# A change to a kernel

A Trainium2 kernel in raw Bass. Each change is traced through the code before it is run; then its result is given, and at the end why.

## The inputs

From the reference program:

~~~python
kernel_name = 'mk_prb_d1_jaxref_r8_ff5d57'
_drawn_inputs = setup_inputs
def setup_inputs(seed: int=0):
    np.random.seed(seed)
    _w = jnp.asarray
    def _L0_attn_setup():
        import jax, jax.numpy as jnp
        import numpy as np
        N_HEAD = 16
        N_EMBD = 128
        CHUNK = 64
        ROPE_BASE = 10000.0
        def _rope_tables(head_dim, chunk_size, dtype):
            inv_freq = 1.0 / ROPE_BASE ** (jnp.arange(0, head_dim, 2, dtype=jnp.float32) / head_dim)
            t = jnp.arange(chunk_size, dtype=jnp.float32)
            freqs = jnp.outer(t, inv_freq)
            return (jnp.cos(freqs).astype(dtype), jnp.sin(freqs).astype(dtype))
        def _apply_rope(x, cos, sin):
            d = x.shape[-1] // 2
            x1, x2 = (x[..., :d], x[..., d:])
            c = cos[None, None, :, None, :]
            s = sin[None, None, :, None, :]
            return jnp.concatenate([x1 * c + x2 * s, -x1 * s + x2 * c], axis=-1)
        key = jax.random.key(seed)
        k1, k2, k3 = jax.random.split(key, 3)
        B, T, C = (4, 512, N_EMBD)
        x = jax.random.normal(k1, (B, T, C), dtype=jnp.float32)
        w_attn = jax.random.normal(k2, (3 * C, C), dtype=jnp.float32) / np.sqrt(C)
        w_proj = jax.random.normal(k3, (C, C), dtype=jnp.float32) / np.sqrt(C)
        return {'x': x, 'w_attn': w_attn, 'w_proj': w_proj}
    _L0_attn_in = _L0_attn_setup()
    def _L0_ffn_setup():
        import jax, jax.numpy as jnp
        import numpy as np
        from jax import lax
        D = 128
        E = 8
        F = 512
        TOP_K = 2
        key = jax.random.key(seed)
        ks = jax.random.split(key, 8)
        s = 0.02
        return {'x': jax.random.normal(ks[0], (4, 256, D), dtype=jnp.float32), 'gate_w': jax.random.normal(ks[1], (D, E), dtype=jnp.float32) * s, 'gate_b': jnp.zeros((E,), dtype=jnp.float32), 'w1': jax.random.normal(ks[2], (E, D, F), dtype=jnp.float32) * s, 'b1': jnp.zeros((E, F), dtype=jnp.float32), 'w2': jax.random.normal(ks[3], (E, F, D), dtype=jnp.float32) * s, 'b2': jnp.zeros((E, D), dtype=jnp.float32)}
    _L0_ffn_in = _L0_ffn_setup()
    _d = {'L0_attn_x': _L0_attn_in['x'], 'L0_attn_w_attn': _L0_attn_in['w_attn'], 'L0_attn_w_proj': _L0_attn_in['w_proj'], 'L0_ffn_gate_w': _L0_ffn_in['gate_w'], 'L0_ffn_gate_b': _L0_ffn_in['gate_b'], 'L0_ffn_w1': _L0_ffn_in['w1'], 'L0_ffn_b1': _L0_ffn_in['b1'], 'L0_ffn_w2': _L0_ffn_in['w2'], 'L0_ffn_b2': _L0_ffn_in['b2']}
    _x0 = _d['L0_attn_x']
    _d['L0_attn_x'] = jax.random.normal(jax.random.fold_in(jax.random.key(seed), 1), (2, 2048, 128), dtype=_x0.dtype)
    del _x0
    return _d
def setup_inputs(seed=0):
    import zlib
    import numpy as np
    out = dict(_drawn_inputs(seed))
    spreads = {'L0_ffn_gate_b': (0.0, 0.1), 'L0_ffn_b1': (0.0, 0.492), 'L0_ffn_b2': (0.0, 0.1)}
    factors = {}
    for name, (base, spread) in spreads.items():
        noise = np.random.default_rng([zlib.crc32(name.encode()), seed]).standard_normal(out[name].shape)
        drawn = base * np.exp(spread * noise) if base else spread * noise
        out[name] = jnp.asarray(drawn.astype(out[name].dtype))
    for name, factor in factors.items():
        out[name] = (out[name] * factor).astype(out[name].dtype)
    return out
~~~

## The kernel

This version passes the check below. Parts that the changes do not touch are left out, as marked.

~~~python
from contextlib import ExitStack
import numpy as np
import concourse.bass as bass
from concourse import mybir
F32 = mybir.dt.float32
I32 = mybir.dt.int32
ALU = mybir.AluOpType
ACT = mybir.ActivationFunctionType
AX = mybir.AxisListType
P = 128
BATCH, SEQ, C = 2, 2048, 128
TOKENS = BATCH * SEQ
TILES = TOKENS // P
HALF = TILES // 2
HEADS, CHUNK = 16, 64
HD = C // HEADS
NJ, NG = 4, 4
GRP = NJ * HD
DIAG = 2 * GRP + HD
SWAP = [i // HD * HD + (i + HD // 2) % HD for i in range(GRP)]
SCALE = 1.0 / float(np.sqrt(HD))
ROPE_BASE = 10000.0
EPS = 1e-5
E, F, TOP_K = 8, 512, 2
FC = F // P
SLOT_TILES = TOKENS * TOP_K // P + E
SLOTS = SLOT_TILES * P
FAR = -3.0e38
K_ID, K_COS, K_SIN, K_MASK = 0, P, P + CHUNK, P + 2 * CHUNK
K_TRI = K_MASK + NJ
K_ONE = K_TRI + P
K_E8 = K_ONE + P
K_STEP = K_E8 + E
K_START = K_STEP + TILES
K_ALL = K_START + SLOT_TILES
W_B1, W_2, W_B2 = F, F + FC, F + FC + FC * C
W_ALL = W_B2 + C
# ... lines 38 to 54 left out
def build(nc, x, w_attn, w_proj, gate_w, gate_b, w1, b1, w2, b2, consts, out):
    with ExitStack() as ctx:
        def sb(name, shape, dt=F32):
            return ctx.enter_context(nc.sbuf_tensor("sb_" + name, shape, dt))
        def sem(name):
            return ctx.enter_context(nc.semaphore(name))
        xg_dram = nc.dram_tensor("slot_rows", [SLOTS, C], F32).ap()
        yg_dram = nc.dram_tensor("slot_results", [SLOTS, C], F32).ap()
        kc = sb("consts", [P, K_ALL])
        acc = sb("acc", [P, TILES, C])
# ... lines 65 to 87 left out
        both = sb("both", [P, E, TILES])
# ... lines 89 to 102 left out
        wt = sb("wt", [P, 2, TILES])
# ... lines 104 to 113 left out
        sm = sb("sm", [P, NJ * NG])
        rc = sb("rc", [P, NJ * NG])
        rexp = sb("rexp", [P, NG, NJ, HD])
        rT = sb("rT", [P, P])
        yT = sb("yT", [P, 2, P])
# ... lines 119 to 122 left out
        ys = sb("ys", [P, 4, P])
        got = [xn, sb("got", [P, TILES, C])]
        qk_ps = ctx.enter_context(nc.psum_tensor("qk_ps", [P, 4, P], F32))
        v_ps = ctx.enter_context(nc.psum_tensor("v_ps", [P, 4, P], F32))
        s_ps = ctx.enter_context(nc.psum_tensor("s_ps", [P, NJ * NG, CHUNK], F32))
        t_ps = ctx.enter_context(nc.psum_tensor("t_ps", [P, 8, P], F32))
        y_ps = ctx.enter_context(nc.psum_tensor("y_ps", [P, 4, P], F32))
        m_ps = ctx.enter_context(nc.psum_tensor("m_ps", [P, 4, P], F32))
        x_in = [sem(f"x_in{i}") for i in range(4)]
        consts_in, wraw_in, gate_in, wall_in = sem("consts_in"), sem("wraw_in"), sem("gate_in"), sem("wall_in")
        fills, wgate_ready, wT_done, wT_copied, table_ready = (
            sem("fills"), sem("wgate_ready"), sem("wT_done"), sem("wT_copied"), sem("table_ready"))
        stats_done, mv_done, power_ready, var_ready, rstd_ready, mshift_ready = (
            sem("stats_done"), sem("mv_done"), sem("power_ready"), sem("var_ready"), sem("rstd_ready"),
            sem("mshift_ready"))
        xn_ready, xnT_done, xnT_ready, lg_done, lg_ready = (
            sem("xn_ready"), sem("xnT_done"), sem("xnT_ready"), sem("lg_done"), sem("lg_ready"))
        route, counted, gap_ready, gap_exp, pos_ready, wt_ready, eid_ready = (
            sem("route"), sem("counted"), sem("gap_ready"), sem("gap_exp"), sem("pos_ready"), sem("wt_ready"),
            sem("eid_ready"))
        zeroed, scattered = sem("zeroed"), sem("scattered")
        qk_done, sines_done, prod_done, sw_done, rot_done, qm_ready, kz_ready, xv_ready = (
            sem("qk_done"), sem("sines_done"), sem("prod_done"), sem("sw_done"), sem("rot_done"), sem("qm_ready"), sem("kz_ready"), sem("xv_ready"))
        v_done, vbd_ready, s_done, max_done, sub_done, exp_done = (
            sem("v_done"), sem("vbd_ready"), sem("s_done"), sem("max_done"), sem("sub_done"), sem("exp_done"))
        sum_done, rc_done, rexp_ready, rT_done, rT_ready = (
            sem("sum_done"), sem("rc_done"), sem("rexp_ready"), sem("rT_done"), sem("rT_ready"))
        t_done, pT_ready, y_done, yT_ready, o_done, acc_done = (
            sem("t_done"), sem("pT_ready"), sem("y_done"), sem("yT_ready"), sem("o_done"), sem("acc_done"))
        xs_in = [sem(f"xs_in{b}") for b in range(2)]
        xsT_done, xsT_ready, wl_ready = sem("xsT_done"), sem("xsT_ready"), sem("wl_ready")
        h_done, hT_ready, yy_done, ys_ready = (
            sem("h_done"), sem("hT_ready"), sem("yy_done"), sem("ys_ready"))
        ys_out = [sem(f"ys_out{b}") for b in range(2)]
        gathered = [sem(f"gathered{b}") for b in range(2)]
        part_done, tile_done, out_done = sem("part_done"), sem("tile_done"), sem("out_done")
        lg_ps = y_ps[:, :, :].rearrange("p a c -> p (a c)")
        XPART = TILES // 4
        PAIR = 16 * 2 * TOP_K
        def at(n, k):
            return isinstance(n, int) and n == k
        def steady(eng, step, first, end, unroll):
            assert (end - first) % unroll == 0
            with eng.Fori(0, (end - first) // unroll, 1) as i:
                for b in range(unroll):
                    step(i * unroll + (first + b), (first + b) % RING, lambda s: True)
        def tail(step, end, first, count):
            for n in range(first, first + count):
                step(n, n % RING, lambda s, n=n: n - s < end)
        def everything(eng, attention, experts, second_attention, between):
            for k in range(HEAD):
                attention(k, k % RING, lambda s: k - s >= 0)
                between(k)
            steady(eng, attention, HEAD, HALF, 2)
            for k in range(LAG):
                tail(attention, HALF, HALF + k, 1)
                experts(k, k % RING, lambda s: k - s >= 0)
            for k in range(LAG, EXPERTS_HEAD):
                experts(k, k % RING, lambda s: True)
            steady(eng, experts, EXPERTS_HEAD, SLOT_TILES - RING, RING)
            tail(experts, SLOT_TILES, SLOT_TILES - RING, RING)
            for k in range(EXPERTS_LAG):
                tail(experts, SLOT_TILES, SLOT_TILES + k, 1)
                second_attention(HALF + k, (HALF + k) % RING, lambda s: k - s >= 0)
            for k in range(EXPERTS_LAG, HEAD):
                second_attention(HALF + k, (HALF + k) % RING, lambda s: k - s >= 0)
            steady(eng, second_attention, HALF + HEAD, TILES, 2)
            tail(second_attention, TILES, TILES, LAG)
        def wait_from(eng, semaphore, value):
            if not isinstance(value, int) or value > 0:
                eng.wait_ge(semaphore, value)
        RING = 4
        LAG, EXPERTS_LAG = 4, 2
        HEAD, EXPERTS_HEAD = 6, 8
        block = ctx.enter_context(nc.Block())
        @block.sync
        def _(sp):
            x_t = x.rearrange("b (t p) c -> p (b t) c", p=P)
            out_t = out.rearrange("b (t p) c -> p (b t) c", p=P)
            def load_x(i):
                sp.dma_start(acc[:, i * XPART:(i + 1) * XPART, :], x_t[:, i * XPART:(i + 1) * XPART, :]).then_inc(x_in[i], 16)
            load_x(0)
            sp.dma_start(kc[:, :], consts).then_inc(consts_in, 16)
            load_x(1)
            load_x(2)
            sp.wait_ge(wgate_ready, 1)
            sp.dma_start(wgate[:, 0:E], gate_w).then_inc(gate_in, 16)
            sp.dma_start(gbias[:, :], gate_b.rearrange("(a e) -> a e", a=1).partition_broadcast(P)
                         .rearrange("p a e -> p (a e)")).then_inc(gate_in, 16)
            load_x(3)
            sp.dma_start(raw[:, 0:3, :], w_attn.rearrange("(s o) c -> o s c", s=3)).then_inc(wraw_in, 16)
            sp.dma_start(raw[:, 3, :], w_proj).then_inc(wraw_in, 16)
            sp.dma_start(raw[0:E * FC, 4, :], b1.rearrange("e (f p) -> (e f) p", p=P)).then_inc(wraw_in, 16)
            sp.wait_ge(fills, 1)
            sp.dma_start(xg_dram.rearrange("(t p) c -> p t c", p=P),
                         zeros[:, :].rearrange("p (a c) -> p a c", a=1).to_broadcast([P, SLOT_TILES, C])).then_inc(zeroed, 16)
            sp.dma_start(wall[:, :, 0:F], w1.rearrange("e c f -> c e f")).then_inc(wall_in, 16)
            for e in range(E):
                sp.dma_start(wall[:, e, W_2:W_B2].rearrange("p (k d) -> p k d", k=FC),
                             w2[e].rearrange("(k p) d -> p k d", p=P)).then_inc(wall_in, 16)
            sp.dma_start(wall[:, :, W_B2:W_ALL], b2.rearrange("(a e) d -> a e d", a=1).partition_broadcast(P)
                         .rearrange("p a e d -> p (a e) d")).then_inc(wall_in, 16)
            xg_t = xg_dram.rearrange("(t p) c -> p t c", p=P)
            yg_t = yg_dram.rearrange("(t p) c -> p t c", p=P)
            def load_slots(m, b):
                sp.dma_start(xs[:, 2 * b:2 * b + 2, :], xg_t[:, bass.ds(m * 2, 2), :]).then_inc(xs_in[b], 16)
            def store_slots(m, b):
                sp.wait_ge(ys_ready, m * 2 + 2)
                sp.dma_start(yg_t[:, bass.ds(m * 2, 2), :], ys[:, 2 * b:2 * b + 2, :]).then_inc(ys_out[b], 16)
            sp.wait_ge(scattered, 16 * TOP_K * TILES)
            for m in range(2):
                load_slots(m, m)
            with sp.Fori(0, SLOT_TILES // 4 - 1, 1) as i:
                for b in range(2):
                    sp.wait_ge(xsT_done, i * 4 + (2 * b + 2))
                    load_slots(i * 2 + (b + 2), b)
                    store_slots(i * 2 + b, b)
            for m in range(SLOT_TILES // 2 - 2, SLOT_TILES // 2):
                store_slots(m, m % 2)
            with sp.Fori(0, TILES // 2, 1) as i:
                sp.wait_ge(tile_done, i * 2 + 2)
                sp.dma_start(out_t[:, bass.ds(i * 2, 2), :], acc[:, bass.ds(i * 2, 2), :]).then_inc(out_done, 16)
            sp.wait_ge(out_done, 16 * (TILES // 2))
        @block.gpsimd
        def _(pool):
            pool.memset(power[:, :], -0.5).then_inc(power_ready, 1)
            pool.wait_ge(power_ready, 1)
            for i in range(4):
                ts = slice(i * XPART, (i + 1) * XPART)
                pool.wait_ge(var_ready, i + 1)
                pool.tensor_tensor(rstd[:, ts], var[:, ts], power[:, ts], ALU.pow).then_inc(rstd_ready, 1)
                pool.wait_ge(rstd_ready, i + 1)
                pool.tensor_tensor(mshift[:, ts], nmean[:, ts], rstd[:, ts], ALU.mult).then_inc(mshift_ready, 1)
            pool.wait_ge(pos_ready, 1)
            pool.wait_ge(zeroed, 16)
            pool.wait_ge(xn_ready, TILES)
            for t in range(TILES):
                for k in range(TOP_K):
                    pool.indirect_dma_start(xg_dram, bass.IndirectOffsetOnAxis(ap=pos[:, k, t:t + 1], axis=0),
                                            xn[:, t, :], None).then_inc(scattered, 16)
            for b in range(2):
                pool.wait_ge(ys_out[b], 16 * (SLOT_TILES // 4))
            pool.wait_ge(scattered, 16 * TOP_K * TILES)
            for t in range(TILES):
                m = t // 2
                if t % 2 == 0 and m >= 2:
                    pool.wait_ge(gathered[m % 2], PAIR * (m // 2))
                for k in range(TOP_K):
                    pool.indirect_dma_start(got[k][:, t, :], None, yg_dram,
                                            bass.IndirectOffsetOnAxis(ap=pos[:, k, t:t + 1], axis=0)).then_inc(gathered[m % 2], 16)
        @block.tensor
        def _(pe):
# ... lines 275 to 292 left out
            for s in range(4):
                pe.transpose(s_ps[:, 2 * s:2 * s + 2, :], raw[:, s, :], ident)
            pe.transpose(m_ps[:, 0, 0:E * FC], raw[0:E * FC, 4, :], kc[0:E * FC, K_ID:K_ID + E * FC]).then_inc(wT_done, 1)
            def route_counts(k):
                if k == 2:
                    pe.wait_ge(route, ROUTE_BOTH)
                    pe.matmul(y_ps[:, 0:2, :], kc[:, K_TRI:K_TRI + P], both[:, :, :], start=True, stop=True)
                    pe.matmul(y_ps[:, 2:4, :], kc[:, K_ONE:K_ONE + P], both[:, :, :], start=True, stop=True).then_inc(counted, 1)
                    pe.wait_ge(route, ROUTE_READ)
            def attention(n, b, has):
                b, a = b % 2, 1 - b % 2
                if has(0):
                    wait_from(pe, prod_done, n)
                    for s in range(2):
                        mm = pe.matmul(qk_ps[:, s, :], wqk[:, s, :], xnT[:, bass.ds(n * P, P)], start=True, stop=True)
                    mm.then_inc(qk_done, 1)
                if has(1):
                    pe.wait_ge(qm_ready, n)
                    pe.wait_ge(kz_ready, n)
                    wait_from(pe, sub_done, n - 1)
                    for c in range(2):
                        cs = slice(CHUNK * c, CHUNK * (c + 1))
                        for j in range(NJ):
                            mm = pe.matmul(s_ps[cs, NG * j:NG * (j + 1), :], qm[:, a, j, cs], kz[:, a, :, cs],
                                           start=True, stop=True)
                    mm.then_inc(s_done, 1)
                if has(2):
                    pe.wait_ge(xv_ready, n - 1)
                    wait_from(pe, vbd_ready, n - 2)
                    for c in range(2):
                        mm = pe.matmul(v_ps[:, c, :], xv[:, b, c, :, :].rearrange("p r t -> p (r t)"), wv[:, :],
                                       start=True, stop=True)
                    mm.then_inc(v_done, 1)
                    pe.wait_ge(exp_done, n - 1)
                    wait_from(pe, pT_ready, n - 2)
                    for s in range(8):
                        mm = pe.transpose(t_ps[:, s, :], pr[:, b, 2 * s:2 * s + 2, :].rearrange("p h k -> p (h k)"), ident)
                    mm.then_inc(t_done, 1)
                if has(3):
                    pe.wait_ge(rexp_ready, n - 2)
                    wait_from(pe, rT_ready, n - 3)
                    wait_from(pe, acc_done, n - 4)
                    pe.transpose(m_ps[:, 0, :], rexp[:, :, :, :].rearrange("p g j d -> p (g j d)"), ident).then_inc(rT_done, 1)
                    pe.wait_ge(pT_ready, n - 2)
                    pe.wait_ge(vbd_ready, n - 2)
                    wait_from(pe, yT_ready, n - 3)
                    for g in range(2):
                        for c in range(2):
                            for j in range(NJ):
                                mm = pe.matmul(y_ps[CHUNK * g:CHUNK * (g + 1), c, :], vbd[:, a, c, g, 2 * GRP * j:2 * GRP * (j + 1)],
                                               pT[:, a, 2 * j + g, :], start=(j == 0), stop=(j == NJ - 1))
                    mm.then_inc(y_done, 1)
                if has(4):
                    pe.wait_ge(yT_ready, n - 3)
                    pe.wait_ge(rT_ready, n - 2 if has(3) else n - 3)
                    if not has(3):
                        pe.wait_ge(acc_done, n - 4)
                    pe.matmul(m_ps[:, 1, :], yT[:, b, :], wp[:, :], start=True, stop=True).then_inc(o_done, 1)
            def experts(n, b, has):
                u, b, a = b, b % 2, 1 - b % 2
                if has(0):
                    pe.wait_ge(xs_in[u // 2], (n - u) * 4 + 16)
                    wait_from(pe, xsT_ready, n)
                    pe.transpose(qk_ps[:, 0, :], xs[:, u, :], ident).then_inc(xsT_done, 1)
                if has(1):
                    pe.wait_ge(xsT_ready, n)
                    pe.wait_ge(wl_ready, n)
                    wait_from(pe, hT_ready, n - 2)
                    for f in range(FC):
                        mm = pe.matmul(s_ps[:, 8 * a + 2 * f:8 * a + 2 * f + 2, :], wl[:, (u - 1) % RING, f * P:(f + 1) * P], xsT[:, a, :],
                                       start=True, stop=True)
                    mm.then_inc(h_done, 1)
                if has(2):
                    pe.wait_ge(hT_ready, n - 1)
                    wait_from(pe, ys_ready, n - 2)
                    for f in range(FC):
                        mm = pe.matmul(v_ps[:, 0, :], hT[:, b, f, :], wl[:, (u - 2) % RING, W_2 + f * C:W_2 + (f + 1) * C],
                                       start=(f == 0), stop=(f == FC - 1))
                    mm.then_inc(yy_done, 1)
            def first_attention(n, b, has):
                if at(n, 0):
                    pe.wait_ge(wT_copied, WT_COPIES)
                attention(n, b, has)
            def experts_between(n, b, has):
                if at(n, 0):
                    pe.wait_ge(prod_done, HALF)
                if at(n, 1):
                    pe.wait_ge(sub_done, HALF)
                if at(n, 2):
                    pe.wait_ge(vbd_ready, HALF)
                experts(n, b, has)
            def second_attention(n, b, has):
                if at(n, HALF):
                    pe.wait_ge(xsT_ready, SLOT_TILES)
                if at(n, HALF + 1):
                    pe.wait_ge(hT_ready, SLOT_TILES)
                if at(n, HALF + 2):
                    pe.wait_ge(ys_ready, SLOT_TILES)
                attention(n, b, has)
            everything(pe, first_attention, experts_between, second_attention, route_counts)
        @block.scalar
        def _(act):
            for t in range(TILES):
                act.wait_ge(mshift_ready, t // XPART + 1)
                act.activation(xn[:, t, :], acc[:, t, :], ACT.Identity, bias=mshift[:, t:t + 1],
                               scale=rstd[:, t:t + 1]).then_inc(xn_ready, 1)
            act.wait_ge(wT_done, 1)
            for s, to in enumerate((wqk[:, 0, :], wqk[:, 1, :], wv[:, :], wp[:, :])):
                act.copy(to.rearrange("p (a c) -> p a c", a=2), s_ps[:, 2 * s:2 * s + 2, :]).then_inc(wT_copied, 1)
            act.copy(wall[:, :, W_B1:W_2], m_ps[:, 0, 0:E * FC].rearrange("p (e f) -> p e f", e=E)).then_inc(wT_copied, 1)
            def route_exp(k):
                if k == 3:
                    act.wait_ge(gap_ready, 1)
                    act.activation(den[:, :], gap[:, :], ACT.Exp).then_inc(gap_exp, 1)
            def attention(n, b, has):
                b, a = b % 2, 1 - b % 2
                if has(0):
                    act.wait_ge(rot_done, n + 1)
                    wait_from(act, s_done, n - 1)
                    for g in range(NG):
                        gs = slice(GRP * g, GRP * (g + 1))
                        ins = act.copy(kz[gs, b, g, :], rot[gs, 1, :])
                    ins.then_inc(kz_ready, 1)
                    for j in range(NJ):
                        ins = act.activation(qm[:, b, j, :], rot[:, 0, :], ACT.Copy, scale=kc[:, K_MASK + j:K_MASK + j + 1])
                    ins.then_inc(qm_ready, 1)
                if has(3):
                    act.wait_ge(rT_done, n - 2)
                    wait_from(act, yT_ready, n - 3)
                    act.copy(rT[:, :], m_ps[:, 0, :]).then_inc(rT_ready, 1)
                if has(1):
                    wait_from(act, v_done, n - 2)
                    act.copy(xv[:, a, :, :, :],
                             xnT[:, bass.ds((n - 1) * P, P)].rearrange("p (c r t) -> p c r t", c=2, r=1)
                             .to_broadcast([P, 2, 2, CHUNK])).then_inc(xv_ready, 1)
                if has(2):
                    act.wait_ge(v_done, n - 1)
                    wait_from(act, y_done, n - 3)
                    for c in range(2):
                        for r in range(2):
                            rs = slice(CHUNK * r, CHUNK * (r + 1))
                            src = v_ps[rs, c, :].rearrange("p (g r j d) -> p j g r d", g=2, r=2, j=NJ)[:, :, :, r, :]
                            dst = vbd[rs, b, c, :, :].rearrange("p g (j w) -> p j g w", j=NJ)[:, :, :, GRP * r:GRP * r + HD]
                            ins = act.copy(dst, src)
                    ins.then_inc(vbd_ready, 1)
                    act.wait_ge(t_done, n - 1)
                    wait_from(act, y_done, n - 3)
                    act.copy(pT[:, b, :, :], t_ps[:, :, :]).then_inc(pT_ready, 1)
                if has(1):
                    act.wait_ge(sub_done, n)
                    act.activation(pr[:, a, :, :], pr[:, a, :, :], ACT.Exp, scale=SCALE).then_inc(exp_done, 1)
            def experts(n, b, has):
                u, b, a = b, b % 2, 1 - b % 2
                if has(1):
                    act.wait_ge(h_done, n)
                    wait_from(act, yy_done, n - 2)
                    for f in range(FC):
                        ins = act.activation(hT[:, a, f, :], s_ps[:, 8 * a + 2 * f:8 * a + 2 * f + 2, :].rearrange("p a c -> p (a c)"),
                                             ACT.Gelu, bias=wl[:, (u - 1) % RING, W_B1 + f:W_B1 + f + 1])
                    ins.then_inc(hT_ready, 1)
            act.wait_ge(fills, 3)
            everything(act, attention, experts, attention, route_exp)
        @block.vector
        def _(dve):
            dve.memset(wgate[:, :], 0.0).then_inc(wgate_ready, 1)
            dve.memset(zeros[:, :], 0.0).then_inc(fills, 1)
            dve.memset(kz[:, :, :, :], 0.0).then_inc(fills, 1)
            dve.memset(vbd[:, :, :, :, :], 0.0).then_inc(fills, 1)
            def row_stats(i):
                ts = slice(i * XPART, (i + 1) * XPART)
                dve.wait_ge(x_in[i], 16)
                for t in range(i * XPART, (i + 1) * XPART):
                    dve.bn_stats(stats[:, t, :], acc[:, t, :]).then_inc(stats_done, 1)
                for t in range(i * XPART, (i + 1) * XPART):
                    dve.wait_ge(stats_done, t + 1)
                    dve.bn_aggr(mv[:, t, :], stats[:, t, :]).then_inc(mv_done, 1)
                dve.wait_ge(mv_done, (i + 1) * XPART)
                dve.tensor_scalar(nmean[:, ts], mv[:, ts, 0], -1.0, None, ALU.mult)
                dve.tensor_scalar(var[:, ts], mv[:, ts, 1], EPS, None, ALU.add).then_inc(var_ready, 1)
            def keep_transposes(g):
                dve.wait_ge(xnT_done, g + 1)
                dve.tensor_copy(xnT[:, 4 * g * P:4 * (g + 1) * P].rearrange("p (u t) -> p u t", u=4),
                                t_ps[:, 4 * (g % 2):4 * (g % 2) + 4, :]).then_inc(xnT_ready, 1)
            for i in range(6):
                if i < 4:
                    row_stats(i)
                if i == 1:
                    dve.wait_ge(consts_in, 16)
                    for f in range(2):
                        for c in range(2):
                            src = kc[:, K_COS + f * CHUNK:K_COS + (f + 1) * CHUNK].rearrange("p (a t) -> p a t", a=1)
                            dve.tensor_copy(table[:, 2 * f:2 * f + 2, c * CHUNK:(c + 1) * CHUNK],
                                            src.to_broadcast([P, 2, CHUNK])).then_inc(table_ready, 1)
                if i >= 2:
                    keep_transposes(2 * i - 4)
# ... lines 488 to 490 left out
            dve.tensor_tensor(lg[:, :, :], lg_ps[:, 0:TILES * E].rearrange("p (t e) -> p t e", e=E),
                              gbias[:, :].rearrange("p (a e) -> p a e", a=1).to_broadcast([P, TILES, E]),
                              ALU.add).then_inc(lg_ready, 1)
            dve.wait_ge(lg_ready, 1)
            steps = [0]
            def then_route(ins):
                ins.then_inc(route, 1)
                steps[0] += 1
                dve.wait_ge(route, steps[0])
            def over_e(v):
                return v.rearrange("p (t a) -> p t a", a=1).to_broadcast([P, TILES, E])
            e8 = kc[:, K_E8:K_E8 + E].rearrange("p (a e) -> p a e", a=1).to_broadcast([P, TILES, E])
            def choose(k):
# ... lines 504 to 511 left out
                else:
                    then_route(dve.tensor_tensor(both[:, :, :].rearrange("p e t -> p t e"), hot[:, 0, :, :], hot[:, 1, :, :], ALU.add))
                    assert steps[0] == ROUTE_BOTH
                    dve.tensor_tensor(gap[:, :], best[:, 1, :], best[:, 0, :], ALU.subtract).then_inc(gap_ready, 1)
            total = y_ps[:, 2:4, :].rearrange("p a c -> p (a c)")
            run_e = run[:, :].rearrange("p (e t) -> p e t", e=E)
            def count_pairs():
                dve.wait_ge(counted, 1)
                then_route(dve.tensor_copy(place[:, :, :].rearrange("p e t -> p (e t)"), total))
                then_route(dve.tensor_tensor_scan(run[:, :], kc[:, K_ONE:K_ONE + 1].to_broadcast([P, E * TILES]),
                                                  place[:, :, :].rearrange("p e t -> p (e t)"), 0.0, ALU.mult, ALU.add))
                then_route(dve.tensor_tensor(place[:, :, :], run_e, place[:, :, :], ALU.subtract))
                then_route(dve.tensor_tensor(place[:, :, :].rearrange("p e t -> p (e t)"), place[:, :, :].rearrange("p e t -> p (e t)"),
                                             y_ps[:, 0:2, :].rearrange("p a c -> p (a c)"), ALU.add))
                assert steps[0] == ROUTE_READ
# ... lines 527 to 539 left out
            def find_places():
                then_route(dve.tensor_tensor(place[:, :, :], place[:, :, :],
                                             shift[:, :].rearrange("p (e a) -> p e a", a=1).to_broadcast([P, E, TILES]), ALU.add))
                for k in range(2):
                    then_route(dve.tensor_tensor(work[:, :, :], hot[:, k, :, :], place[:, :, :].rearrange("p e t -> p t e"), ALU.mult))
                    then_route(dve.tensor_reduce(posf[:, k, :], work[:, :, :], AX.X, ALU.add))
                dve.tensor_copy(pos[:, :, :], posf[:, :, :]).then_inc(pos_ready, 1)
            def tiles_and_weights():
                then_route(dve.tensor_tensor(late[:, :, :],
                                             kc[0:1, K_START:K_START + SLOT_TILES].rearrange("p (t a) -> p t a", a=1).to_broadcast([1, SLOT_TILES, E]),
                                             ends[0:1, :].rearrange("p (a e) -> p a e", a=1).to_broadcast([1, SLOT_TILES, E]), ALU.is_ge))
                then_route(dve.tensor_reduce(eidf[:, :], late[:, :, :], AX.X, ALU.add))
                then_route(dve.tensor_scalar(eidf[:, :], eidf[:, :], float(E - 1), None, ALU.min))
                dve.tensor_copy(eid[:, :], eidf[:, :]).then_inc(eid_ready, 1)
                dve.wait_ge(gap_exp, 1)
                then_route(dve.tensor_scalar(wt[:, 1, :], den[:, :], 1.0, None, ALU.add))
                then_route(dve.reciprocal(wt[:, 0, :], wt[:, 1, :]))
                assert steps[0] == ROUTE_END - 1
                then_route(dve.tensor_tensor(wt[:, 1, :], den[:, :], wt[:, 0, :], ALU.mult))
            def route_part(k):
                if k < 2:
                    choose(k)
                if k == 2:
                    count_pairs()
                if k == 3:
                    lay_out()
                if k == 4:
                    find_places()
                if k == 5:
                    tiles_and_weights()
            def attention(n, b, has):
                b, a = b % 2, 1 - b % 2
                if has(0):
                    dve.wait_ge(qk_done, n + 1)
                    wait_from(dve, rot_done, n)
                    dve.tensor_tensor(rp[:, 2:4, :], qk_ps[:, 0:2, :], table[:, 2:4, :], ALU.mult).then_inc(sines_done, 1)
                    dve.wait_ge(sines_done, n + 1)
                    dve.tensor_tensor(rp[:, 0:2, :], qk_ps[:, 0:2, :], table[:, 0:2, :], ALU.mult).then_inc(prod_done, 1)
                    dve.stream_shuffle(sw[:, :, :], rp[:, 2:4, :], SWAP).then_inc(sw_done, 1)
                    dve.wait_ge(prod_done, n + 1)
                    dve.wait_ge(sw_done, n + 1)
                    wait_from(dve, kz_ready, n)
                    wait_from(dve, qm_ready, n)
                    dve.tensor_tensor(rot[:, :, :], rp[:, 0:2, :], sw[:, :, :], ALU.add).then_inc(rot_done, 1)
                if has(1):
                    dve.wait_ge(s_done, n)
                    wait_from(dve, sub_done, n - 1)
                    dve.tensor_reduce(mx[:, :], s_ps[:, :, :], AX.X, ALU.max).then_inc(max_done, 1)
                    dve.wait_ge(max_done, n)
                    wait_from(dve, t_done, n - 2)
                    wait_from(dve, sum_done, n - 2)
                    dve.tensor_tensor(pr[:, a, :, :], s_ps[:, :, :],
                                      mx[:, :].rearrange("p (h a) -> p h a", a=1).to_broadcast([P, NJ * NG, CHUNK]),
                                      ALU.subtract).then_inc(sub_done, 1)
                if has(2):
                    dve.wait_ge(exp_done, n - 1)
                    wait_from(dve, rc_done, n - 2)
                    dve.tensor_reduce(sm[:, :], pr[:, b, :, :], AX.X, ALU.add).then_inc(sum_done, 1)
                    dve.wait_ge(sum_done, n - 1)
                    wait_from(dve, rexp_ready, n - 2)
                    dve.reciprocal(rc[:, :], sm[:, :]).then_inc(rc_done, 1)
                    dve.wait_ge(rc_done, n - 1)
                    wait_from(dve, rT_done, n - 2)
                    dve.tensor_copy(rexp[:, :, :, :].rearrange("p g j d -> p j g d"),
                                    rc[:, :].rearrange("p (j g a) -> p j g a", j=NJ, a=1).to_broadcast([P, NJ, NG, HD])
                                    ).then_inc(rexp_ready, 1)
                if has(3):
                    dve.wait_ge(y_done, n - 2)
                    dve.wait_ge(rT_ready, n - 2)
                    wait_from(dve, o_done, n - 4)
                    for c in range(2):
                        cs = slice(CHUNK * c, CHUNK * (c + 1))
                        ins = dve.tensor_tensor(yT[:, a, cs], y_ps[:, c, cs], rT[:, cs], ALU.mult)
                    ins.then_inc(yT_ready, 1)
                if has(4):
                    dve.wait_ge(o_done, n - 3)
                    dve.tensor_tensor(acc[:, bass.ds(n - 4, 1), :], acc[:, bass.ds(n - 4, 1), :], m_ps[:, 1:2, :],
                                      ALU.add).then_inc(acc_done, 1)
            def combine(m, b, t0):
                dve.wait_ge(gathered[b], (m - b) * (PAIR // 2) + PAIR)
                for k in range(TOP_K):
                    for u in range(2):
                        here = acc[:, bass.ds(t0 + u, 1), :]
                        ins = dve.scalar_tensor_tensor(out=here, in0=got[k][:, bass.ds(t0 + u, 1), :],
                                                       scalar=wt[:, k, bass.ds(t0 + u, 1)], in1=here,
                                                       op0=ALU.mult, op1=ALU.add)
                        ins.then_inc(part_done if k == 0 else tile_done, 1)
                    if k == 0:
                        dve.wait_ge(part_done, (m + 1) * 2)
            def attention_and_combine(n, b, has):
                attention(n, b, has)
                if has(4):
                    dve.wait_ge(acc_done, n - 3)
                    combine(n - (4 + HALF), b % 2, (n - (4 + HALF)) * 2)
            def copy_weights(n, u):
                e = nc.vector.value_load(eid[0:1, bass.ds(n, 1)], min_val=0, max_val=E - 1)
                wait_from(dve, ys_ready, n - 3)
                dve.tensor_copy(wl[:, u:u + 1, :], wall[:, bass.ds(e, 1), :]).then_inc(wl_ready, 1)
            def experts(n, b, has):
                u, b = b, b % 2
                if at(n, 0):
                    copy_weights(0, 0)
                if has(0):
                    dve.wait_ge(xsT_done, n + 1)
                    wait_from(dve, h_done, n - 1)
                    dve.tensor_copy(xsT[:, b, :], qk_ps[:, 0, :]).then_inc(xsT_ready, 1)
                if has(-1):
                    copy_weights(n + 1, (u + 1) % RING)
                if has(2):
                    dve.wait_ge(yy_done, n - 1)
                    w = (u + 2) % RING
                    wait_from(dve, ys_out[w // 2], (n - (2 + w)) * 4)
                    dve.tensor_tensor(ys[:, w, :], v_ps[:, 0, :], wl[:, w, W_B2:W_B2 + C], ALU.add).then_inc(ys_ready, 1)
            def experts_between(n, b, has):
                if at(n, 0):
                    dve.wait_ge(wall_in, 16 * (E + 2))
                    dve.wait_ge(wT_copied, WT_COPIES)
                    dve.wait_ge(eid_ready, 1)
                experts(n, b, has)
            def first_attention(n, b, has):
                if at(n, 0):
                    dve.wait_ge(table_ready, 4)
                attention(n, b, has)
            everything(dve, first_attention, experts_between, attention_and_combine, route_part)
ROUTE_BOTH = 12
ROUTE_READ = ROUTE_BOTH + 4
ROUTE_END = ROUTE_READ + 10 + 4 + 3 + 3
WT_COPIES = 5
_INS = ["L0_attn_x", "L0_attn_w_attn", "L0_attn_w_proj", "L0_ffn_gate_w", "L0_ffn_gate_b",
        "L0_ffn_w1", "L0_ffn_b1", "L0_ffn_w2", "L0_ffn_b2"]
def kernel(**inputs):
    import concourse.bacc as bacc
    from concourse.bass_utils import run_bass_kernel_spmd
    nc = bacc.Bacc("TRN2", target_bir_lowering=False, num_devices=1)
    arrays = {"in_" + n: np.ascontiguousarray(inputs[n]) for n in _INS}
    arrays["in_consts"] = constants()
    aps = [nc.dram_tensor(n, a.shape, mybir.dt.from_np(a.dtype), kind="ExternalInput").ap() for n, a in arrays.items()]
    out = nc.dram_tensor("out_0", (BATCH, SEQ, C), F32, kind="ExternalOutput").ap()
    build(nc, *aps, out)
    r = run_bass_kernel_spmd(nc, [arrays], core_ids=[0])
    return r.results[0]["out_0"]
~~~

## The check

Each version is built for the chip and then run in the instruction-level simulator with its race detector on. The run must end, and the outputs must be finite and agree with the reference within bounds. A version can fail by a data race, a semaphore race, a deadlock, NaN or inf, wrong values, a read of memory that it has not written, or a refusal by the build. The simulator fills memory that was never written with NaN and refuses most reads of bytes that still belong to an earlier tile. The race detector takes semaphore waits and drains, with what follows from them, as order. Queue order serves between TensorE's matmuls and transposes, except in the row-tile case below; on another engine it does not order a compute instruction's write after an earlier compute instruction's read, whatever the distance. It also counts as data races, when nothing orders them, two engines on one PSUM bank and 32-partition quadrant, reads included; two matmuls from different row tiles of one tiling mode into one bank and quadrant; and two Pool instructions in which different Q7 cores both read or both write the same 16 partitions, the cores being counted from each operand's start partition. A wait on an engine's compute instruction covers its earlier compute instructions. Most reads of SBUF or PSUM bytes last written under another tensor's name are refused, padding included.

## Change 1, to the kernel above

~~~diff
--- before.py
+++ after.py
@@ -137,8 +137,8 @@
             sem("mshift_ready"))
         xn_ready, xnT_done, xnT_ready, lg_done, lg_ready = (
             sem("xn_ready"), sem("xnT_done"), sem("xnT_ready"), sem("lg_done"), sem("lg_ready"))
-        route, counted, gap_ready, gap_exp, pos_ready, wt_ready, eid_ready = (
-            sem("route"), sem("counted"), sem("gap_ready"), sem("gap_exp"), sem("pos_ready"), sem("wt_ready"),
+        route, counted, gap_ready, gap_exp, pos_ready, eid_ready = (
+            sem("route"), sem("counted"), sem("gap_ready"), sem("gap_exp"), sem("pos_ready"),
             sem("eid_ready"))
         zeroed, scattered = sem("zeroed"), sem("scattered")
         qk_done, sines_done, prod_done, sw_done, rot_done, qm_ready, kz_ready, xv_ready = (
@@ -155,7 +155,7 @@
             sem("h_done"), sem("hT_ready"), sem("yy_done"), sem("ys_ready"))
         ys_out = [sem(f"ys_out{b}") for b in range(2)]
         gathered = [sem(f"gathered{b}") for b in range(2)]
-        part_done, tile_done, out_done = sem("part_done"), sem("tile_done"), sem("out_done")
+        scaled, part_done, tile_done, out_done = sem("scaled"), sem("part_done"), sem("tile_done"), sem("out_done")
         lg_ps = y_ps[:, :, :].rearrange("p a c -> p (a c)")
         XPART = TILES // 4
         PAIR = 16 * 2 * TOP_K
@@ -192,7 +192,7 @@
             if not isinstance(value, int) or value > 0:
                 eng.wait_ge(semaphore, value)
         RING = 4
-        LAG, EXPERTS_LAG = 4, 2
+        LAG, EXPERTS_LAG = 5, 2
         HEAD, EXPERTS_HEAD = 6, 8
         block = ctx.enter_context(nc.Block())
         @block.sync
@@ -240,7 +240,7 @@
             for m in range(SLOT_TILES // 2 - 2, SLOT_TILES // 2):
                 store_slots(m, m % 2)
             with sp.Fori(0, TILES // 2, 1) as i:
-                sp.wait_ge(tile_done, i * 2 + 2)
+                sp.wait_ge(tile_done, i + 1)
                 sp.dma_start(out_t[:, bass.ds(i * 2, 2), :], acc[:, bass.ds(i * 2, 2), :]).then_inc(out_done, 16)
             sp.wait_ge(out_done, 16 * (TILES // 2))
         @block.gpsimd
@@ -329,10 +329,6 @@
                         mm = pe.transpose(t_ps[:, s, :], pr[:, b, 2 * s:2 * s + 2, :].rearrange("p h k -> p (h k)"), ident)
                     mm.then_inc(t_done, 1)
                 if has(3):
-                    pe.wait_ge(rexp_ready, n - 2)
-                    wait_from(pe, rT_ready, n - 3)
-                    wait_from(pe, acc_done, n - 4)
-                    pe.transpose(m_ps[:, 0, :], rexp[:, :, :, :].rearrange("p g j d -> p (g j d)"), ident).then_inc(rT_done, 1)
                     pe.wait_ge(pT_ready, n - 2)
                     pe.wait_ge(vbd_ready, n - 2)
                     wait_from(pe, yT_ready, n - 3)
@@ -344,10 +340,11 @@
                     mm.then_inc(y_done, 1)
                 if has(4):
                     pe.wait_ge(yT_ready, n - 3)
-                    pe.wait_ge(rT_ready, n - 2 if has(3) else n - 3)
-                    if not has(3):
-                        pe.wait_ge(acc_done, n - 4)
+                    wait_from(pe, acc_done, n - 4)
                     pe.matmul(m_ps[:, 1, :], yT[:, b, :], wp[:, :], start=True, stop=True).then_inc(o_done, 1)
+                if has(3):
+                    pe.wait_ge(rexp_ready, n - 2)
+                    pe.transpose(m_ps[:, 0, :], rexp[:, :, :, :].rearrange("p g j d -> p (g j d)"), ident).then_inc(rT_done, 1)
             def experts(n, b, has):
                 u, b, a = b, b % 2, 1 - b % 2
                 if has(0):
@@ -406,6 +403,10 @@
                     act.activation(den[:, :], gap[:, :], ACT.Exp).then_inc(gap_exp, 1)
             def attention(n, b, has):
                 b, a = b % 2, 1 - b % 2
+                if has(4):
+                    act.wait_ge(rT_done, n - 3)
+                    wait_from(act, yT_ready, n - 4)
+                    act.copy(rT[:, :], m_ps[:, 0, :]).then_inc(rT_ready, 1)
                 if has(0):
                     act.wait_ge(rot_done, n + 1)
                     wait_from(act, s_done, n - 1)
@@ -416,10 +417,6 @@
                     for j in range(NJ):
                         ins = act.activation(qm[:, b, j, :], rot[:, 0, :], ACT.Copy, scale=kc[:, K_MASK + j:K_MASK + j + 1])
                     ins.then_inc(qm_ready, 1)
-                if has(3):
-                    act.wait_ge(rT_done, n - 2)
-                    wait_from(act, yT_ready, n - 3)
-                    act.copy(rT[:, :], m_ps[:, 0, :]).then_inc(rT_ready, 1)
                 if has(1):
                     wait_from(act, v_done, n - 2)
                     act.copy(xv[:, a, :, :, :],
@@ -450,8 +447,20 @@
                         ins = act.activation(hT[:, a, f, :], s_ps[:, 8 * a + 2 * f:8 * a + 2 * f + 2, :].rearrange("p a c -> p (a c)"),
                                              ACT.Gelu, bias=wl[:, (u - 1) % RING, W_B1 + f:W_B1 + f + 1])
                     ins.then_inc(hT_ready, 1)
+            def attention_and_scale(n, b, has):
+                attention(n, b, has)
+                if has(4):
+                    m = n - (4 + HALF)
+                    if at(n, HALF + 4):
+                        act.wait_ge(route, ROUTE_END)
+                    act.wait_ge(gathered[b % 2], (m - b % 2) * (PAIR // 2) + PAIR)
+                    for k in range(TOP_K):
+                        for u in range(2):
+                            rows = got[k][:, bass.ds(m * 2 + u, 1), :]
+                            ins = act.activation(rows, rows, ACT.Copy, scale=wt[:, k, bass.ds(m * 2 + u, 1)])
+                    ins.then_inc(scaled, 1)
             act.wait_ge(fills, 3)
-            everything(act, attention, experts, attention, route_exp)
+            everything(act, attention, experts, attention_and_scale, route_exp)
         @block.vector
         def _(dve):
             dve.memset(wgate[:, :], 0.0).then_inc(wgate_ready, 1)
@@ -567,7 +576,7 @@
                     find_places()
                 if k == 5:
                     tiles_and_weights()
-            def attention(n, b, has):
+            def attention(n, b, has, meanwhile=None):
                 b, a = b % 2, 1 - b % 2
                 if has(0):
                     dve.wait_ge(qk_done, n + 1)
@@ -576,61 +585,66 @@
                     dve.wait_ge(sines_done, n + 1)
                     dve.tensor_tensor(rp[:, 0:2, :], qk_ps[:, 0:2, :], table[:, 0:2, :], ALU.mult).then_inc(prod_done, 1)
                     dve.stream_shuffle(sw[:, :, :], rp[:, 2:4, :], SWAP).then_inc(sw_done, 1)
+                if has(5):
+                    dve.wait_ge(o_done, n - 4)
+                    if has(4):
+                        dve.wait_ge(rT_ready, n - 3)
+                    dve.tensor_tensor(acc[:, bass.ds(n - 5, 1), :], acc[:, bass.ds(n - 5, 1), :], m_ps[:, 1:2, :],
+                                      ALU.add).then_inc(acc_done, 1)
+                if has(0):
                     dve.wait_ge(prod_done, n + 1)
                     dve.wait_ge(sw_done, n + 1)
                     wait_from(dve, kz_ready, n)
                     wait_from(dve, qm_ready, n)
                     dve.tensor_tensor(rot[:, :, :], rp[:, 0:2, :], sw[:, :, :], ALU.add).then_inc(rot_done, 1)
+                if has(4):
+                    dve.wait_ge(y_done, n - 3)
+                    dve.wait_ge(rT_ready, n - 3)
+                    wait_from(dve, o_done, n - 5)
+                    for c in range(2):
+                        cs = slice(CHUNK * c, CHUNK * (c + 1))
+                        ins = dve.tensor_tensor(yT[:, b, cs], y_ps[:, c, cs], rT[:, cs], ALU.mult)
+                    ins.then_inc(yT_ready, 1)
+                if meanwhile is not None and has(5):
+                    meanwhile(0)
                 if has(1):
                     dve.wait_ge(s_done, n)
                     wait_from(dve, sub_done, n - 1)
                     dve.tensor_reduce(mx[:, :], s_ps[:, :, :], AX.X, ALU.max).then_inc(max_done, 1)
+                if has(3):
+                    dve.wait_ge(sum_done, n - 2)
+                    wait_from(dve, rexp_ready, n - 3)
+                    dve.reciprocal(rc[:, :], sm[:, :]).then_inc(rc_done, 1)
+                if has(1):
                     dve.wait_ge(max_done, n)
                     wait_from(dve, t_done, n - 2)
                     wait_from(dve, sum_done, n - 2)
                     dve.tensor_tensor(pr[:, a, :, :], s_ps[:, :, :],
                                       mx[:, :].rearrange("p (h a) -> p h a", a=1).to_broadcast([P, NJ * NG, CHUNK]),
                                       ALU.subtract).then_inc(sub_done, 1)
+                if has(3):
+                    dve.wait_ge(rc_done, n - 2)
+                    wait_from(dve, rT_done, n - 3)
+                    dve.tensor_copy(rexp[:, :, :, :].rearrange("p g j d -> p j g d"),
+                                    rc[:, :].rearrange("p (j g a) -> p j g a", j=NJ, a=1).to_broadcast([P, NJ, NG, HD])
+                                    ).then_inc(rexp_ready, 1)
+                if meanwhile is not None and has(5):
+                    meanwhile(1)
                 if has(2):
                     dve.wait_ge(exp_done, n - 1)
                     wait_from(dve, rc_done, n - 2)
                     dve.tensor_reduce(sm[:, :], pr[:, b, :, :], AX.X, ALU.add).then_inc(sum_done, 1)
-                    dve.wait_ge(sum_done, n - 1)
-                    wait_from(dve, rexp_ready, n - 2)
-                    dve.reciprocal(rc[:, :], sm[:, :]).then_inc(rc_done, 1)
-                    dve.wait_ge(rc_done, n - 1)
-                    wait_from(dve, rT_done, n - 2)
-                    dve.tensor_copy(rexp[:, :, :, :].rearrange("p g j d -> p j g d"),
-                                    rc[:, :].rearrange("p (j g a) -> p j g a", j=NJ, a=1).to_broadcast([P, NJ, NG, HD])
-                                    ).then_inc(rexp_ready, 1)
-                if has(3):
-                    dve.wait_ge(y_done, n - 2)
-                    dve.wait_ge(rT_ready, n - 2)
-                    wait_from(dve, o_done, n - 4)
-                    for c in range(2):
-                        cs = slice(CHUNK * c, CHUNK * (c + 1))
-                        ins = dve.tensor_tensor(yT[:, a, cs], y_ps[:, c, cs], rT[:, cs], ALU.mult)
-                    ins.then_inc(yT_ready, 1)
-                if has(4):
-                    dve.wait_ge(o_done, n - 3)
-                    dve.tensor_tensor(acc[:, bass.ds(n - 4, 1), :], acc[:, bass.ds(n - 4, 1), :], m_ps[:, 1:2, :],
-                                      ALU.add).then_inc(acc_done, 1)
-            def combine(m, b, t0):
-                dve.wait_ge(gathered[b], (m - b) * (PAIR // 2) + PAIR)
-                for k in range(TOP_K):
-                    for u in range(2):
-                        here = acc[:, bass.ds(t0 + u, 1), :]
-                        ins = dve.scalar_tensor_tensor(out=here, in0=got[k][:, bass.ds(t0 + u, 1), :],
-                                                       scalar=wt[:, k, bass.ds(t0 + u, 1)], in1=here,
-                                                       op0=ALU.mult, op1=ALU.add)
-                        ins.then_inc(part_done if k == 0 else tile_done, 1)
+            def attention_and_combine(n, b, has):
+                m = n - (5 + HALF)
+                def combine(k):
+                    pair = acc[:, bass.ds(m * 2, 2), :]
+                    dve.wait_ge(scaled, m + 1)
                     if k == 0:
-                        dve.wait_ge(part_done, (m + 1) * 2)
-            def attention_and_combine(n, b, has):
-                attention(n, b, has)
-                if has(4):
-                    dve.wait_ge(acc_done, n - 3)
-                    combine(n - (4 + HALF), b % 2, (n - (4 + HALF)) * 2)
+                        dve.wait_ge(acc_done, n - 4)
+                    else:
+                        dve.wait_ge(part_done, m + 1)
+                    dve.tensor_tensor(pair, pair, got[k][:, bass.ds(m * 2, 2), :], ALU.add).then_inc(tile_done if k else part_done, 1)
+                attention(n, b, has, combine)
             def copy_weights(n, u):
                 e = nc.vector.value_load(eid[0:1, bass.ds(n, 1)], min_val=0, max_val=E - 1)
                 wait_from(dve, ys_ready, n - 3)
~~~

### Trace

1. Hunks in order.
- `wt_ready` dropped, `scaled` added.
- `LAG` 4 to 5; `HEAD` stays 6, `EXPERTS_HEAD` 8.
- SP: `tile_done` wait becomes `i + 1`.
- PE: the `rexp` transpose into `m_ps[:, 0, :]` moves behind the projection into `m_ps[:, 1, :]`. The waits on `rT_ready` go; `acc_done, n - 4` moves to `has(4)`.
- ACT: the `rT` copy moves to `has(4)`, first in the step. A new `attention_and_scale` scales `got[k]` in place and increments `scaled`.
- DVE: the `acc` add moves to `has(5)`, the `yT` multiply to `has(4)` with slot `b`, and reciprocal and `rexp` to `has(3)`. `combine` becomes two pair adds.

2. Counts per stage. A stage `has(s)` at step n handles tile n − s. Its semaphore reads n − s + 1 afterwards, and n − s before it.

3. `yT` and the projection. DVE step n, `has(4)`, writes `yT[:, b, cs]` for tile n − 4 and brings `yT_ready` to n − 3. PE step n, `has(4)`, waits `yT_ready, n - 3` and reads `yT[:, b, :]`: same step, same slot. The earlier reader of slot b was PE step n − 2, which brought `o_done` to n − 5, and DVE has `wait_from(dve, o_done, n - 5)`. That reuse is ordered.

4. `y_ps`. PE step n, `has(3)`, writes tile n − 3 after `wait_from(pe, yT_ready, n - 3)`, which is DVE step n's multiply of tile n − 4. That multiply waits `y_done, n - 3`, produced at PE step n − 1. For n = 3 the wait value is 0 and is skipped; route reads are covered by `pe.wait_ge(route, ROUTE_READ)` after step 2. For n = 4, DVE needs `y_done` 1 from PE step 3, and PE then needs `yT_ready` 1. No gap here.

5. The bank `m_ps`. It is [128, 4, 128] fp32, 2048 bytes per partition, one bank. The Trainium skill, page PSUM — Partial Sum Buffer, says two engines on the same bank and quadrant collide even at different columns, reads included. Four users share it:
- PE projection(n): brings `o_done` to n − 3.
- PE transpose(n): brings `rT_done` to n − 2.
- ACT copy(n): waits `rT_done, n - 3` (transpose n − 1), brings `rT_ready` to n − 3.
- DVE add(n): waits `o_done, n - 4` (projection n − 1), brings `acc_done` to n − 4.

Is each cross-engine pair ordered, with the `rT_ready` waits removed from PE?
- ACT copy(n) against add(n): `dve.wait_ge(rT_ready, n - 3)` under `has(4)` puts the copy first.
- Projection(n) against add(n): `wait_from(pe, acc_done, n - 4)`.
- Projection(n) against copy(n): `yT_ready, n - 3` follows the multiply, which waited `rT_ready, n - 3`.
- Transpose(n) comes after those same waits in PE's stream when `has(4)` holds. It also has step `has(3)`'s `yT_ready, n - 3`, so copy(n) has read slot 0 before the overwrite.
- Copy(n+1) waits `rT_done` n − 2. A wait on an instruction covers the earlier projection(n), and projection(n) followed add(n).
- Add(n+1) waits `rT_ready` n − 2, so it follows copy(n+1) and transpose(n).

The steady state is a chain.

6. Edges of that chain.
- n = 3: first transpose, no earlier attention user. The early `act.copy(wall..., m_ps[:, 0, ...])` is covered by `pe.wait_ge(wT_copied, WT_COPIES)`.
- n = 4: `acc_done` 0 is skipped.
- Tail n = 19: `has(3)` is false, and the projection waits `yT_ready` 16 and `acc_done` 15.
- n = 20: only `has(5)`. The add waits `o_done` 16; the last copy, `rT_ready` 16, was awaited at step 19.
- Second half: transpose at n = 19 waits `yT_ready` 16 but not `acc_done` 16 directly. It waits `rexp_ready` 17, from DVE's second-half step 19, which is later on DVE than the first half's add(20) and so covers it.
- Second-half n = 20: the projection waits `acc_done` 16, already met.

7. `rT`, `rc`, `sm`, `rexp`.
- Copy(n) overwrites `rT` after `yT_ready, n - 4`, the multiply of step n − 1.
- Reciprocal(n) waits `sum_done, n - 2` (sum of step n − 1) and `rexp_ready, n - 3` (last reader of `rc`).
- `rexp` copy(n) waits `rc_done, n - 2` and `rT_done, n - 3` (transpose n − 1).
- Sum(n) overwrites `sm` after `rc_done, n - 2`, this step's reciprocal.
- Transpose(n) waits `rexp_ready, n - 2`, same step.
- The subtract into `pr[:, a]` waits `sum_done, n - 2`, the sum of step n − 1, which read that slot.

All of these values match their producers.

8. Can a step deadlock? The order within step n runs: ACT copy (needs PE n − 1), PE qk (needs `prod_done` n), DVE rope, add, `rot` (needs `kz_ready` n from ACT n − 1), multiply, ACT `kz`/`qm`. PE scores need `qm_ready` n from step n − 1. DVE max follows, then reciprocal, subtract and `rexp`. PE `v` needs `xv_ready` n − 1, and PE transposes need `exp_done` n − 1, both from step n − 1. ACT `vbd` needs `v_done` n − 1 from PE step n, which has no dependency on later ACT work. PE `y` needs `pT_ready` and `vbd_ready` n − 2 from step n − 1. ACT exp needs `sub_done` n; DVE sum needs `exp_done` n − 1 from step n − 1. No back edge appears.

9. Loop shape. In `steady`, `has` is always true. The first steady step is 6 (or 22), so n − 5 ≥ 1 and register waits are positive. The tails run n = 16..20 and 32..36. Experts steps 0..4 interleave and 5..7 follow. With `SLOT_TILES` = 72 the steady span is 60, divisible by 4. Attention step 20 has no PE or ACT work, and the experts handoffs (`prod_done`, `sub_done`, `vbd_ready` at 16) are reached in steps 15, 16 and 17.

10. Scaling on ACT. m = n − 20, for n = 20..35, gives m = 0..15.
- `gathered[b % 2]` is waited at (m − b%2)·32 + 64, with `PAIR` = 64: m = 0 gives 64, m = 2 gives 128, m = 15 gives 14·32 + 64 = 512 = 8·64. Parity of n equals parity of m.
- Pool waits `gathered[m % 2]` before issuing the next group, so each awaited value is a whole group.
- `wt` is written in `tiles_and_weights`. The assert fixes `ROUTE_END - 1` before the last `then_route`, so `route` reaches 36 with the final `wt` write. `at(n, HALF + 4)` fires because n = 20 < 22 is unrolled.
- The gathers need all `ys_out`, finished by experts step 73, which precedes step 20.
- ACT's earlier writes of `xn` (`got[0]`) precede the gathers through `xn_ready` and `scattered`.
- The operands are SBUF fp32 with a one-column scale. A Copy with a pointer scale and register offsets on ACT already build in this kernel, but separately. The Trainium skill does not say whether a register-offset pointer scale on ScalarE is accepted; its ScalarE page does list per-partition pointer scales as legal.

11. Combining on DVE. m = n − 21, for n = 21..36, gives 0..15. `scaled, m + 1` comes from ACT step n − 1. `acc_done, n - 4` = m + 17 tiles must cover tiles 2m and 2m + 1, that is 2m + 2 ≤ m + 17, true for m ≤ 15. At m = 15 the wait is 32 and add(36) writes tile 31 just before. `part_done, m + 1` orders the two pair adds. `tile_done` reaches m + 1 and totals 16, matching SP's `i + 1`. No later add touches a stored pair: add(n) writes tile m + 16 ≥ 2m + 1.

12. Weighing. No race, deadlock or wrong index was found. The riskiest new access is the PE transpose into `m_ps[:, 0, :]` without its `rT_ready` wait. It is closed by `wait_from(pe, yT_ready, n - 3)` together with `wait_from(pe, acc_done, n - 4)`, and at second-half step 19 by `pe.wait_ge(rexp_ready, n - 2)`. The remaining risk is a build refusal of the register-offset scale or of register use on ACT. The forecast is a pass.

Verdict before the run: it passes the check (chance of passing: 80 in 100).

### Result

The version passed the check.

## Why change 1 passed

A near version failed with a data race:

~~~text
PsumBankConflict: PSUM bank conflict (core 0): DVE READ(m_ps) and the earlier Activation READ(m_ps) both use PSUM bank 7, partitions 0-31, and nothing orders them: the earlier instruction is Activation instruction #103 and engine DVE is only synchronized with Activation instructions through #87.
Prior Instruction I-2027 : ACT TensorCopy wait:S[yT_ready]>=1 out=[dt.float32@sb_rT_set:[[128, 128], [1, 128]]] in=[dt.float32@m_ps_set:[[512, 128], [1, 128]]]  update:S[rT_ready]++1
[cut]
~~~

From that version to this one:

~~~diff
--- before.py
+++ after.py
@@ -589,5 +589,5 @@
                     dve.wait_ge(o_done, n - 4)
                     if has(4):
-                        dve.wait_ge(rT_done, n - 3)
+                        dve.wait_ge(rT_ready, n - 3)
                     dve.tensor_tensor(acc[:, bass.ds(n - 5, 1), :], acc[:, bass.ds(n - 5, 1), :], m_ps[:, 1:2, :],
                                       ALU.add).then_inc(acc_done, 1)
~~~

The weakest place is `m_ps`, which is [128, 4, 128] fp32, 2048 bytes per partition, one bank. Two readers of it share step n, as they did before the change, but projection(n), which then ordered them through `rT_ready` and `o_done`, no longer stands between them. ACT runs `act.copy(rT[:, :], m_ps[:, 0, :])`, which brings `rT_ready` to n − 3, and DVE adds `m_ps[:, 1:2, :]` into `acc`. The rule comes from the Trainium skill, page PSUM — Partial Sum Buffer, and the check applies it too: two engines on one bank and quadrant collide, read against read and disjoint columns included. The line `dve.wait_ge(rT_ready, n - 3)` under `has(4)` puts the copy before the add. The next copy waits `rT_done` from a transpose that follows `wait_from(pe, acc_done, n - 4)`. At the last step, n = 20 or 36, there is no copy, and the multiply of the step before awaited the last one.

The near version waits `rT_done, n - 3` instead. That is the PE transpose which the ACT copy also waits for, so both readers are released by one event and nothing orders them. The message names the pair's ACT side: I-2027 reads `m_ps`, writes `rT` and updates `rT_ready`; its wait `yT_ready>=1` gives n − 4 = 1, so likely n = 5, the first step with `has(5)`. The DVE read is likely that add. On the chip this pair was not run.

The trace in hindsight. Step 5 decided it: it treated `m_ps` as one bank, listed four users, and closed ACT copy(n) against add(n) with `dve.wait_ge(rT_ready, n - 3)`, the line the near version lacks.

Step 8 stands, with its sentence "`vbd` needs `v_done` n − 1 from PE step n, which has no dependency on later ACT work"; 

The result settles the doubt of step 10: the build accepts the register-offset scale `wt[:, k, bass.ds(m * 2 + u, 1)]` on ACT. Step 10's count `route` = 36 rested on the printed asserts, with `choose` partly and `lay_out` wholly left out. Step 12 ranked the transpose riskiest; the near run failed at the add.

To carry over. When a reordering puts a ScalarE read and a VectorE read of one PSUM bank and quadrant into the same step, even at different columns, check that something orders them, for example that one reader waits, directly or through a chain of waits on a third engine, on a semaphore that the other reader, or a later compute instruction of its engine, increments. A wait on the producer that both readers share does not order them.
